# A change to a kernel

A Trainium2 kernel in raw Bass. Each change is traced through the code before it is run; then its result is given, and at the end why.

## The inputs

The reference program's inputs, by name, type and shape:

~~~text
x: float32 [4, 1024, 256]
ctx_1024: float32 [4, 77, 256]
mask_BxSxS2_bk1: bool [4, 1024, 77]
L0_attn_Wq: float32 [256, 256]
L0_attn_bq: float32 [256]
L0_attn_Wk: float32 [256, 256]
L0_attn_bk: float32 [256]
L0_attn_Wv: float32 [256, 256]
L0_attn_bv: float32 [256]
L0_attn_Wo: float32 [256, 256]
L0_attn_bo: float32 [256]
L0_attn_W_cross: float32 [16, 16, 16]
L0_attn_shift_weights: float32 [16, 8]
L0_attn_gate: float32 [16]
L0_xattn_Wq: float32 [256, 256]
L0_xattn_Wk: float32 [256, 256]
L0_xattn_Wv: float32 [256, 256]
L0_xattn_Wo: float32 [256, 256]
L0_ffn_w_gate: int32 [768, 256]
L0_ffn_w_up: int32 [768, 256]
L0_ffn_w_down: int32 [256, 768]
~~~

## The kernel

This version passes the check below. Parts that the changes do not touch are left out, as marked.

~~~python
from contextlib import ExitStack
import concourse.bass as bass
from concourse import mybir
F32 = mybir.dt.float32
F32R = mybir.dt.float32r
BF16 = mybir.dt.bfloat16
I32 = mybir.dt.int32
U8 = mybir.dt.uint8
ALU = mybir.AluOpType
ACT = mybir.ActivationFunctionType
AX = mybir.AxisListType.X
P = 128
# ... lines 13 to 15 left out
SLOTS = 6
Q_RUNS = ((0, 0, 3), (3, 0, 2), (5, 0, 1))
K_RUNS = ((0, 0, 3), (3, 1, 2), (5, 2, 1))
def need(eng, semaphore, count):
    if count > 0:
        eng.wait_ge(semaphore, count)
def program(nc, x, ctx_t, mask_t, Wq, bq, Wk_t, bk, Wv_t, bv, Wo_t, bo, W_cross, shift_w, gate,
            xWq, xWk, xWv, xWo, gate_t, up_t, down_t, out):
    B, S, D = x.shape
    S2 = ctx_t.shape[2]
    H, HD = W_cross.shape[0], W_cross.shape[1]
    MS = shift_w.shape[1]
    HID = gate_t.shape[1]
    KT = D // P
    HT = HID // P
    CH = 512
    J = CH // P
    G = B * H // HG
    GB = H // HG
    HP = P // HD
    SK = 80
    R = SLOTS * HD
    RM = R + 2
    MR = 96
    VW = 2 * HD
    VC = HD + 1
    NKT = S // P
    NB = 3
    SCALE = float(HD) ** -0.5
    WSCALE = 1.0 / 127.0
    NCH = B * S // CH
    DT = S * H // P
    assert (D, HD, S, S2 <= SK, HG * VW, NCH) == (256, 16, 1024, True, P, 2 * B)
    def dram(name, shape, dt):
        return nc.dram_tensor(name, shape, dt, kind="Internal").ap()
    qk3 = dram("qk3", (2, B, KT, 3, P, S), BF16)
    vs = dram("vs", (G, P, NKT, VC * HG), F32)
    rd3 = dram("rd3", (B, 3, H, S), BF16)
    xq3 = dram("xq3", (B, KT, 3, P, S), BF16)
    xk3 = dram("xk3", (KT, 3, P, B * SK), BF16)
    od2 = dram("od2", (G, HG, 2, HD, S), F32)
    rdn2 = dram("rdn2", (G * HG, S), F32)
    xv = x.rearrange("b (h j p) d -> (b h) p j d", j=J, p=P)
    ov = out.rearrange("b (h j p) d -> (b h) p j d", j=J, p=P)
    root = ExitStack()
    with root:
        side = ["left"]
        def sb(scope, name, shape, dt=F32):
            return scope.enter_context(nc.sbuf_tensor(name, shape, dt, side=side[0]))
        def sem(name):
            return root.enter_context(nc.semaphore(name))
        def sems(name, n):
            return [sem(f"{name}{i}") for i in range(n)]
        bank = [root.enter_context(nc.psum_tensor(f"bank{i}", [P, 512], F32)) for i in range(8)]
# ... lines 70 to 84 left out
        xres = sb(root, "xres", [P, NCH, J, D])
        wo = sb(root, "wo", [P, KT, D])
        xwq = sb(root, "xwq", [P, KT, D])
        xwo = sb(root, "xwo", [P, KT, D])
        bo_b = sb(root, "bo_b", [P, D])
        vx = sb(root, "vx", [SK, B, H, VW])
        NSUM = J + 7
        def moments(v, s_sum, c, src, stat, mom, ve, sign=1.0):
            for j in range(J):
                nc.vector.bn_stats(stat[:, j], src[:, j]).then_inc(s_sum, 1)
            v.wait_ge(s_sum, NSUM * c + J)
            even, odd = stat[:, :, 1], stat[:, :, 4]
            nc.vector.tensor_tensor(mom[:, 1], even, odd, ALU.add).then_inc(s_sum, 1)
            nc.vector.tensor_tensor(mom[:, 2], even, odd, ALU.subtract).then_inc(s_sum, 1)
            nc.vector.tensor_tensor(mom[:, 3], stat[:, :, 2], stat[:, :, 5], ALU.add).then_inc(s_sum, 1)
            v.wait_ge(s_sum, NSUM * c + J + 3)
            nc.vector.tensor_scalar(mom[:, 0], mom[:, 1], 0.5 * sign, None, ALU.mult).then_inc(s_sum, 1)
            nc.vector.scalar_tensor_tensor(mom[:, 4], mom[:, 2], 0.25, mom[:, 2], ALU.mult, ALU.mult).then_inc(s_sum, 1)
            nc.vector.tensor_scalar(mom[:, 5], mom[:, 3], 1.0 / D, EPS, ALU.mult, ALU.add).then_inc(s_sum, 1)
            v.wait_ge(s_sum, NSUM * c + J + 6)
            nc.vector.tensor_tensor(ve, mom[:, 4], mom[:, 5], ALU.add).then_inc(s_sum, 1)
# ... lines 106 to 113 left out
        qkv = root.enter_context(ExitStack())
        wq = sb(qkv, "wq", [P, 2, KT, D], F32R)
        wk = sb(qkv, "wk", [P, 2, KT, D], F32R)
        wv = sb(qkv, "wv", [P, 2, KT, D], F32R)
        qkb = sb(qkv, "qkb", [P, 2, KT])
        bv_b = sb(qkv, "bv_b", [P, D])
        n_q = sb(qkv, "n_q", [P, KT, D])
        n_k = sb(qkv, "n_k", [P, KT, D])
        n_v = sb(qkv, "n_v", [P, KT, D])
        bq_c = sb(qkv, "bq_c", [P, KT])
        wc = sb(qkv, "wc", [P, KT, HD])
        sw = sb(qkv, "sw", [P, KT, MS])
        gt = sb(qkv, "gt", [P, KT])
        ge = sb(qkv, "ge", [P, KT])
        gs = sb(qkv, "gs", [P, 2, KT])
        blk = sb(qkv, "blk", [P, P])
        tau = sb(qkv, "tau", [P, MS, P])
        mix = sb(qkv, "mix", [P, KT, P])
        ablk = sb(qkv, "ablk", [P, KT, P])
        trif = sb(qkv, "trif", [P, 2, P])
        self_ = sb(qkv, "self_", [3 * H, KT, P])
        stat = sb(qkv, "a_stat", [P, 2, J, 6])
# ... lines 136 to 141 stand in the diff
        rest = sb(qkv, "a_rest", [P, 4, CH])
        vst = sb(qkv, "a_vst", [P, 2, GB, J, VC, HG])
        xwk = sb(qkv, "xwk", [P, KT, D])
        xwv = sb(qkv, "xwv", [P, KT, D])
        ctx = sb(qkv, "ctx", [P, KT, B * S2])
# ... lines 147 to 153 stand in the diff
        s_ctx = sem("a_ctx")
        s_later = sem("a_later")
        s_g = sem("a_g")
        s_con = sem("a_con")
        s_a = sem("a_a")
        s_v = sem("a_v")
        s_ab = sem("a_ab")
        s_fold = sem("a_fold")
        s_wqh = sem("a_wqh")
        s_wh = sem("a_wh")
        s_wl = sem("a_wl")
        s_kl = sem("a_kl")
        s_cx = sem("a_cx")
        s_vx = sem("a_vx")
        s_kh = sem("a_kh")
        s_kp = sem("a_kp")
        s_sum = sem("a_sum")
        s_pow = sem("a_pow")
        s_xn = sem("a_xn_")
        s_tr = sem("a_tr")
        s_xh = sem("a_xh")
        s_xt = sem("a_xt")
        s_qk = sem("a_qk")
        s_hi = sem("a_hi")
        s_r = sem("a_r")
        s_m = sem("a_m")
        s_lo = sem("a_lo")
        s_vm = sem("a_vm")
        s_ve = sem("a_ve_")
        so = sems("a_so", 2)
# ... lines 184 to 210 stand in the diff
                sp.dma_start(dst[:], src.rearrange("(t p) n -> p t n", p=P)).then_inc(s_later, 16)
            sp.dma_start(bo_b[:], bo.rearrange("(a n) -> a n", a=1).to_broadcast([P, D])).then_inc(s_later, 16)
            def chunk(c):
# ... lines 214 to 220 stand in the diff
                             vst[:, u].rearrange("p g j d h -> p g (j d h)")).then_inc(vo[u], 16)
                if c == 1:
                    for o in range(KT):
                        sp.wait_ge(s_kp, 3 * KT)
                        sp.dma_start(xk3[o].rearrange("c p s -> p c s"),
                                     kp[:, o].rearrange("p c b s -> p c (b s)")).then_inc(ko, 16)
                if c in (3, 4):
                    for w in range(2):
                        sp.wait_ge(so[w], 64)
                        sp.wait_ge(vo[w], 16)
                    sp.wait_ge(s_set, c - 2)
                    load_self(sp, c - 3)
            for c in range(NCH):
                chunk(c)
            for u in range(2):
                sp.wait_ge(so[u], 64 * B)
                sp.wait_ge(vo[u], 16 * B)
            sp.wait_ge(ko, 16 * KT)
            sp.wait_ge(s_later, 16 * 4)
        def qkv_gpsimd(g):
            nc.gpsimd.memset(blk[:], 1.0).then_inc(s_g, 1)
            nc.gpsimd.memset(tau[:], 0.0).then_inc(s_g, 1)
            nc.gpsimd.memset(ident[:], 0.0).then_inc(s_g, 1)
            nc.gpsimd.memset(mhalf[:], -0.5).then_inc(s_g, 1)
            g.wait_ge(s_g, 4)
            nc.gpsimd.affine_select(out=blk[:], in_=blk[:], compare_op=ALU.is_ge, fill=0.0,
                                    base=0, pattern=[[-HD, HP], [0, HD]], channel_multiplier=1).then_inc(s_g, 1)
            nc.gpsimd.affine_select(out=tau[:], in_=tau[:], compare_op=ALU.not_equal, fill=1.0,
                                    base=0, pattern=[[-1, MS], [1, P]], channel_multiplier=-1).then_inc(s_g, 1)
            nc.gpsimd.affine_select(out=ident[:], in_=ident[:], compare_op=ALU.not_equal, fill=1.0,
                                    base=0, pattern=[[-1, P]], channel_multiplier=1).then_inc(s_g, 1)
            g.wait_ge(s_g, 7)
            nc.gpsimd.affine_select(out=blk[:], in_=blk[:], compare_op=ALU.is_ge, fill=0.0,
                                    base=HD - 1, pattern=[[HD, HP], [0, HD]], channel_multiplier=-1).then_inc(s_g, 1)
            g.wait_ge(s_g, 8)
# ... lines 256 to 267 stand in the diff
                                    base=0, pattern=[[1, P]], channel_multiplier=-1).then_inc(s_con, 1)
            for part in range(3):
                nc.gpsimd.affine_select(out=self_[:], in_=self_[:], compare_op=ALU.not_equal, fill=1.0,
# ... lines 271 to 279 stand in the diff
                nc.gpsimd.tensor_scalar(negid[:, h, :], ident[0:MR, 0:SK], NEG, None, ALU.mult).then_inc(s_con, 1)
            nc.gpsimd.tensor_copy(identb[:], ident[:]).then_inc(s_con, 1)
            nc.gpsimd.tensor_copy(sel[:], self_[:]).then_inc(s_con, 1)
            g.wait_ge(s_con, 10 + 3 * HG + 2)
            g.wait_ge(s_kl, 2)
            def low(c, n):
# ... lines 286 to 293 stand in the diff
                if c + 2 < NCH:
                    power1(g, c + 2)
                low(c, 2)
                low(c, 3)
            g.wait_ge(s_lo, 4 * NCH)
        def power1(g, c):
# ... lines 300 to 316 stand in the diff
                    nc.vector.tensor_tensor(xnt[:, c % 2, 1, k], bank[TB[k]][:], xnt[:, c % 2, 0, k].bitcast(F32),
                                            ALU.subtract).then_inc(s_xt, 1)
            def split(c, n):
                u = c % 2
                v.wait_ge(s_hi, 4 * c + n + 1)
                need(v, s_lo, 4 * (c - 1) + n + 1)
# ... lines 323 to 328 stand in the diff
            nc.vector.reciprocal(ge[:], ge[:]).then_inc(s_v, 1)
            v.wait_ge(s_v, 2)
# ... lines 331 to 336 stand in the diff
                    if s == 0:
                        nc.vector.tensor_scalar(mix[:, t, :], tau[:, 0, :], sw[:, t, 0:1], None, ALU.mult).then_inc(s_v, 1)
                    else:
                        v.wait_ge(s_v, n - KT + 1)
                        nc.vector.scalar_tensor_tensor(mix[:, t, :], tau[:, s, :], sw[:, t, s:s + 1],
                                                       mix[:, t, :], ALU.mult, ALU.add).then_inc(s_v, 1)
                    n += 1
            for t in range(KT):
                v.wait_ge(s_v, n - KT + 1)
                nc.vector.tensor_scalar(mix[:, t, :], mix[:, t, :], gs[:, 1, t:t + 1], None, ALU.mult).then_inc(s_v, 1)
                n += 1
            for t in range(KT):
                v.wait_ge(s_v, n - KT + 1)
                nc.vector.scalar_tensor_tensor(
                    mix[:, t, :].rearrange("p (h g) -> p h g", h=HP),
                    wc[:, t:t + 1, :].to_broadcast([P, HP, HD]), gs[:, 0, t:t + 1],
                    mix[:, t, :].rearrange("p (h g) -> p h g", h=HP), ALU.mult, ALU.add).then_inc(s_v, 1)
                n += 1
            for t in range(KT):
                v.wait_ge(s_v, n - KT + 1 + t)
# ... lines 357 to 368 stand in the diff
                ps = bank[CTXK[o]][:, 0:B * S2].rearrange("p (b s) -> p b s", b=B)
                v.wait_ge(s_kh, o + 1)
                nc.vector.tensor_tensor(kr[:, o], ps, kp[:, o, 2, :, 0:S2], ALU.subtract).then_inc(s_kp, 1)
                v.wait_ge(s_kp, 3 * o + 1)
# ... lines 373 to 379 stand in the diff
                if c + 1 < NCH:
                    turned_low(c + 1)
                if c + 2 < NCH:
# ... lines 383 to 390 stand in the diff
                    for i in range(2):
                        m = nc.vector.tensor_tensor(
                            vst[:, c % 2, :, 2 * w + i, 0:HD].rearrange("p g d h -> p g h d"),
                            bank[VB[w]][:, i * D:(i + 1) * D].rearrange("p (g h d) -> p g h d", g=GB, h=HG),
                            bv_b[:].rearrange("p (g h d) -> p g h d", g=GB, h=HG), ALU.add)
                    m.then_inc(s_ve, 1)
# ... lines 397 to 408 stand in the diff
            nc.scalar.activation(wv[:, 0], n_v[:], ACT.Identity).then_inc(s_wh, 1)
            def turned(c):
                need(a, s_vm, 2 * (c - 1))
# ... lines 412 to 434 stand in the diff
                                     bias=qkb[:, n // KT, n % KT:n % KT + 1]).then_inc(s_hi, 1)
            def middle(c, n):
                a.wait_ge(s_r, 4 * c + n + 1)
                nc.scalar.activation(parts[:, c % 2, n, part_at(n, 1)], rest[:, n], ACT.Identity).then_inc(s_m, 1)
            a.wait_ge(s_a, 2)
            for c in range(NCH):
                need(a, so[c % 2], 64 * (c // 2))
                high(c, 0)
                high(c, 1)
                middle(c, 0)
                if c + 1 < NCH:
                    turned(c + 1)
                high(c, 2)
                middle(c, 1)
# ... lines 449 to 454 stand in the diff
                for k in range(KT):
                    need(t, s_xt, KT * (c - 1) + k + 1)
                    for j in range(J):
                        m = nc.tensor.transpose(bank[TB[k]][:, j * P:(j + 1) * P],
                                                xn[:, c % 2, j, k * P:(k + 1) * P], ident[:])
                    m.then_inc(s_tr, 1)
            def values(c, w):
                need(t, s_ve, 2 * (c - 1) + w + 1)
                if c == 0:
                    t.wait_ge(s_kp, 3 * KT)
                for i in range(2):
                    tok = slice((2 * w + i) * P, (2 * w + i + 1) * P)
# ... lines 467 to 472 stand in the diff
            for k in range(KT):
                for o in range(KT):
                    m = nc.tensor.matmul(bank[FOLD[k]][:, o * P:(o + 1) * P],
# ... lines 476 to 512 stand in the diff
                    if n == 1 and c + 1 < NCH:
                        turn(c + 1)
                values(c, 0)
                values(c, 1)
            t.wait_ge(s_xt, KT * NCH)
            t.wait_ge(s_r, 4 * (NCH - 1) + 1)
        def self_plan():
            mx_units, st_units, sets = [], [], []
            for half in range(2):
                for r in range(4):
                    if half:
                        mx_units += [(half, 1, r, h, 1, 0, 512, False) for h in range(HG)]
                    hb = HG // (r + 1)
                    mx_units += [(half, 2 * half, r, h, hb, half * 512, (r + 1) * P, True)
                                 for h in range(0, HG, hb)]
            for half in range(2):
                for kt in range(4 * half + 4):
                    diag = kt >= 4 * half
                    q0 = (kt % 4) * P if diag else 0
# ... lines 532 to 560 left out
        stq, stk, va = [], [], []
        def place_self(scope, n):
            for i in range(len(stq), len(stq) + n):
                stq.append(sb(scope, f"stq{i}", [P, 2, HG, 512], BF16))
                stk.append(sb(scope, f"stk{i}", [P, HG, S], BF16))
# ... lines 566 to 575 left out
        s_set = sem("b_set")
# ... lines 577 to 588 left out
        def self_constants(g, i0, i1):
            for i in range(i0, i1):
                nc.gpsimd.memset(stk[i][R:RM], -1.0).then_inc(s_set, 1)
            g.wait_ge(s_set, i1)
        def load_self(eng, g):
            b, i, n = g // GB, g % GB, g % NB
            heads = slice(HG * (i % 2), HG * (i % 2 + 1))
            for slot, first, number in Q_RUNS:
                for c in range(2):
                    eng.dma_start(stq[n][HD * slot:HD * (slot + number), c],
                                  qk3[0, b, i // 2, first:first + number, :, c * 512:(c + 1) * 512]
                                  .rearrange("c (r h) s -> (c r) h s", h=HP)[:, heads]).then_inc(ld[n], 16)
            for slot, first, number in K_RUNS:
                eng.dma_start(stk[n][HD * slot:HD * (slot + number)],
                              qk3[1, b, i // 2, first:first + number]
                              .rearrange("c (r h) s -> (c r) h s", h=HP)[:, heads]).then_inc(ld[n], 16)
            eng.dma_start(va[n][:].rearrange("p n d h -> p n (d h)"), vs[g]).then_inc(ld[n], 16)
        def self_sync(sp):
            def maxima(g, c):
                sp.wait_ge(s_mxe, g * NMX + ring.index(("t", c)) + 1)
                for t in range(2):
                    sp.dma_start(stq[g % NB][R + t:R + t + 1, c].rearrange("a h q -> a (h q)"),
                                 mrow[16 * t:16 * (t + 1), g % 2, c]).then_inc(md[g % 2][c], 16)
            def store(g):
                b, i = g // GB, g % GB
                sp.wait_ge(s_u, 2 * g + 2)
                for h in range(HG):
                    row = HD * (HG * (i % 2) + h)
                    sp.dma_start(oall[row:row + HD, b, i // 2],
                                 u_out[h * VW:h * VW + HD, g % 2]).then_inc(us[g % 2], 16)
                    row = S // DT * (HG * i + h)
                    sp.dma_start(den[row:row + S // DT, b],
                                 u_out[h * VW + HD:h * VW + VC, g % 2]
# ... lines 622 to 638 left out
        def self_gpsimd(g):
# ... lines 640 to 645 left out
            for c in range(NCH):
                nc.gpsimd.tensor_tensor(xres[:, c], xres[:, c], bo_b[:, None, :].to_broadcast([P, J, D]),
# ... lines 648 to 650 left out
        def self_vector(v, first):
# ... lines 652 to 665 left out
            def parts_of_max(g, c, N):
# ... lines 667 to 674 left out
                nc.vector.tensor_tensor(mt[:, c, 1], m, mt[:, c, 0], ALU.subtract).then_inc(s_mt, 1)
# ... lines 676 to 688 left out
        def self_scalar(a):
            def outputs(g, c):
# ... lines 691 to 693 left out
                nc.scalar.activation(u_out[:, g % 2, c * 512:(c + 1) * 512], bank[PVB[c]][:],
                                     ACT.Identity).then_inc(s_u, 1)
            for i in range(2, NB):
                a.wait_ge(s_set, i + 1)
# ... lines 698 to 710 left out
        def self_tensor(t, first):
            def maxima(g, n):
# ... lines 713 to 724 left out
                for h in range(hb):
                    mm = nc.tensor.matmul(dst[:, h * w:(h + 1) * w],
                                          stq[i][0:R, half, h0 + h, r * P:(r + 1) * P],
                                          stk[i][0:R, h0 + h, k0:k0 + w],
# ... lines 729 to 733 left out
            def scores(g, u):
# ... lines 735 to 740 left out
                for h in range(hb):
                    mm = nc.tensor.matmul(dst[:, h * n:(h + 1) * n],
                                          stk[i][0:RM, h0 + h, kt * P:(kt + 1) * P], stq[i][0:RM, half, h0 + h, q0:q0 + n],
# ... lines 744 to 748 left out
            def products(g, s):
# ... lines 750 to 753 left out
                for h in range(HG):
                    mm = nc.tensor.matmul(bank[PVB[half]][h * VW:h * VW + VC, q0:512], va[g % NB][:, kt, :, h],
# ... lines 756 to 764 left out
            t.wait_ge(s_set, NB)
# ... lines 766 to 808 left out
        def shares(v, b):
# ... lines 810 to 814 left out
            for part in range(2):
                v.wait_ge(s_rd, n + 2 * part + 1)
                nc.vector.tensor_copy(r3[:, q, part], den[:, b]).then_inc(s_rd, 1)
                v.wait_ge(s_rd, n + 2 * part + 2)
                if part == 0:
                    nc.vector.tensor_tensor(den[:, b], den[:, b], r3[:, q, 0], ALU.subtract).then_inc(s_rd, 1)
                else:
                    nc.vector.tensor_tensor(r3[:, q, 2], den[:, b], r3[:, q, 1], ALU.subtract).then_inc(s_rd, 1)
        def spread(t, c, k):
# ... lines 824 to 827 left out
            nc.tensor.matmul(bank[EB if c < N_EARLY else BB[k]][:], sel[:, k], rd[:, b, u * CH:(u + 1) * CH],
                             start=True, stop=True).then_inc(s_bc, 1)
        def quotients(v, c, k):
            b, u = c // 2, c % 2
            v.wait_ge(s_bc, KT * c + k + 1)
            o = oall[:, b, k, u * CH:(u + 1) * CH]
            nc.vector.tensor_tensor(o, bank[EB if c < N_EARLY else BB[k]][:], o, ALU.mult).then_inc(s_on, 1)
        def project2(t, c):
            t.wait_ge(s_on, KT * (c + 1))
            for w in range(2):
                need(t, s_x1, 2 * (c - 1) + w + 1)
                for i in range(2):
                    for k in range(KT):
                        mm = nc.tensor.matmul(bank[OB[w]][:, i * D:(i + 1) * D],
                                              oall[:, c // 2, k, (c % 2) * CH + (2 * w + i) * P:(c % 2) * CH + (2 * w + i + 1) * P], wo[:, k],
                                              start=(k == 0), stop=(k == KT - 1))
                mm.then_inc(s_pj, 1)
        def sums2(v, c):
            u = c % 3
            v.wait_ge(s_xb, c + 1)
            for w in range(2):
                v.wait_ge(s_pj, 2 * c + w + 1)
                x_ = xres[:, c, 2 * w:2 * w + 2].rearrange("p j d -> p (j d)")
# ... lines 851 to 853 left out
            moments(v, cs_sum, c, xres[:, c], cstat[:, u], cmom[:, u], cve[:, u], -1.0)
        def power2(g, c):
# ... lines 856 to 860 left out
            nc.gpsimd.tensor_tensor(cneg[:, u], cmom[:, u, 0], crstd[:, u], ALU.mult).then_inc(cs_nm, 1)
# ... lines 862 to 880 left out
        def mid_sync(sp):
            def store_queries(c, n):
                b, u = c // 2, c % 2
                sp.wait_ge(cs_lo, KT * c + n + 1)
                sp.dma_start(xq3[b, n, :, :, u * CH:(u + 1) * CH].rearrange("c p s -> p c s"),
                             cparts[:, u, n]).then_inc(cso[u], 16)
            load_later(sp)
            store_shares(sp, B - 1)
            load_shares(sp, B - 1)
# ... lines 890 to 896 left out
            for w in range(2):
                sp.wait_ge(cso[w], 16 * KT * B)
        def mid_gpsimd(g):
            def low(c, n):
                g.wait_ge(cs_m, KT * c + n + 1)
                nc.gpsimd.tensor_tensor(cparts[:, c % 2, n, 2], crest[:, n], cparts[:, c % 2, n, 1],
                                        ALU.subtract).then_inc(cs_lo, 1)
# ... lines 904 to 910 left out
        def mid_vector(v):
            def split(c, n):
                v.wait_ge(cs_hi, KT * c + n + 1)
                need(v, cs_lo, KT * (c - 1) + n + 1)
                nc.vector.scalar_tensor_tensor(crest[:, n], bank[QB[n]][:], SCALE, cparts[:, c % 2, n, 0],
                                               ALU.mult, ALU.subtract).then_inc(cs_r, 1)
            shares(v, B - 1)
# ... lines 918 to 928 left out
        def mid_scalar(a):
            def normalise(c):
                a.wait_ge(cs_nm, c + 1)
                need(a, cs_tr, KT * (c - 1))
                for j in range(J):
                    nc.scalar.activation(cxn[:, c % 2, j], xres[:, c, j], ACT.Identity,
                                         scale=crstd[:, c % 3, j:j + 1],
                                         bias=cneg[:, c % 3, j:j + 1]).then_inc(cs_xn, 1)
            def turned(c):
                need(a, cs_q, KT * (c - 1))
                for k in range(KT):
                    a.wait_ge(cs_tr, KT * c + k + 1)
                    nc.scalar.activation(cxnt[:, c % 2, k], bank[TB2[k]][:], ACT.Identity).then_inc(cs_xt, 1)
            def middle(c, n):
                a.wait_ge(cs_r, KT * c + n + 1)
                nc.scalar.activation(cparts[:, c % 2, n, 1], crest[:, n], ACT.Identity).then_inc(cs_m, 1)
# ... lines 945 to 947 left out
            for c in range(NCH):
                need(a, cso[c % 2], 16 * KT * (c // 2))
                for n in range(KT):
                    a.wait_ge(cs_q, KT * c + n + 1)
                    nc.scalar.activation(cparts[:, c % 2, n, 0], bank[QB[n]][:], ACT.Identity, scale=SCALE).then_inc(cs_hi, 1)
# ... lines 953 to 960 left out
        def mid_tensor(t):
            def turn(c):
                t.wait_ge(cs_xn, J * (c + 1))
                for k in range(KT):
                    need(t, cs_xt, KT * (c - 1) + k + 1)
                    for j in range(J):
                        mm = nc.tensor.transpose(bank[TB2[k]][:, j * P:(j + 1) * P],
                                                 cxn[:, c % 2, j, k * P:(k + 1) * P], ident[:])
                    mm.then_inc(cs_tr, 1)
# ... lines 970 to 974 left out
            turn(0)
            for c in range(NCH):
# ... lines 977 to 986 left out
                if c + 1 < NCH:
                    turn(c + 1)
# ... lines 989 to 1025 left out
        def load_later(sp):
            sp.wait_ge(s_u, 2 * G)
            for slot, first, number in K_RUNS:
                for o in range(KT):
                    sp.dma_start(xstk[HD * slot:HD * (slot + number), o * HP:(o + 1) * HP]
                                 .rearrange("p h b s -> p h (b s)"),
                                 xk3[o, first:first + number].rearrange("c (r h) s -> (c r) h s", h=HP)).then_inc(s_kx, 16)
            sp.dma_start(mku[0:S2], mask_t).then_inc(s_mu, 16)
            sp.wait_ge(s_pad, 2)
            sp.dma_start(mk[S2:MR].rearrange("p b s -> p (b s)").rearrange("p (n s) -> p n s", s=512),
                         ones[S2:MR, None, :].to_broadcast([MR - S2, B * S // 512, 512])).then_inc(xs_set, 16)
            sp.dma_start(xstk[R:RM].rearrange("p h b s -> p (h b s)").rearrange("p (n s) -> p n s", s=512),
                         minus[:, None, :].to_broadcast([2, H * B * SK // 512, 512])).then_inc(xs_set, 16)
# ... lines 1039 to 1046 left out
        def ffn_weight_high(a, x):
# ... lines 1048 to 1050 left out
            nc.scalar.activation(i.bitcast(F32), i, ACT.Identity, scale=WSCALE).then_inc(s_ff, 1)
            a.wait_ge(s_ff, 2 * x + 1)
            nc.scalar.activation(piece((wg, wu, wd)[n][:, 0], j), i.bitcast(F32), ACT.Identity).then_inc(s_ff, 1)
        def ffn_weight_low(g, x):
# ... lines 1055 to 1057 left out
            nc.gpsimd.tensor_tensor(piece(w[:, 1], j), iw[:, n % 2, j * PW:(j + 1) * PW].bitcast(F32),
                                    piece(w[:, 0], j).bitcast(F32), ALU.subtract).then_inc(s_fl, 1)
        def masks(a):
            a.wait_ge(s_mu, 16)
            nc.scalar.activation(mk[0:S2], mku[0:S2], ACT.Identity).then_inc(s_mk, 1)
        def load_cross(sp, g):
            b, i = g // GB, g % GB
            for slot, first, number in Q_RUNS:
                for c in range(2):
                    sp.dma_start(xstq[i][HD * slot:HD * (slot + number), c],
                                 xq3[b, i // 2, first:first + number, :, c * 512:(c + 1) * 512]
                                 .rearrange("c (r h) s -> (c r) h s", h=HP)
                                 [:, HG * (i % 2):HG * (i % 2 + 1)]).then_inc(xld[i], 16)
        def cross_sync(sp, first):
            def maxima(g, c):
                sp.wait_ge(xs_mxe, g * NMX2 + ring2.index(("t", c)) + 1)
                for t in range(2):
                    sp.dma_start(xstq[g % GB][R + t:R + t + 1, c].rearrange("a h q -> a (h q)"),
# ... lines 1076 to 1114 left out
        def cross_vector(v, first):
            def item(g, n):
# ... lines 1117 to 1126 left out
                if r == 3:
# ... lines 1128 to 1131 left out
                    nc.vector.tensor_tensor(xmt[:, half, 1], top, xmt[:, half, 0], ALU.subtract).then_inc(xs_mt, 1)
# ... lines 1133 to 1147 left out
        def cross_scalar(a):
            def outputs(g, c):
# ... lines 1150 to 1152 left out
                nc.scalar.activation(xu[:, g % 2, c * 512:(c + 1) * 512], bank[PVB[c]][:],
                                     ACT.Identity).then_inc(xs_u, 1)
# ... lines 1155 to 1167 left out
        def cross_tensor(t, first):
            def maxima(g, n):
# ... lines 1170 to 1180 left out
                for h in range(HG):
                    nc.tensor.matmul(dst[:, h * SK:(h + 1) * SK], xstq[i][0:R, m // 4, h, m % 4 * P:(m % 4 + 1) * P],
                                     xstk[0:R, i * HG + h, b], start=(h == 0), stop=False, skip_group_check=True)
                nc.tensor.matmul(dst[:, 0:HG * SK], mk[:, b, m * P:(m + 1) * P], negid[:].rearrange("k h l -> k (h l)"),
                                 start=False, stop=True, skip_group_check=True).then_inc(xs_mxf, 1)
            def scores(g, u):
# ... lines 1187 to 1192 left out
                q = slice(half * 512, half * 512 + 512)
                at = (i * HG + h) * B * SK + b * SK
                cols = min(P, H * B * SK - at)
                nc.tensor.matmul(dst[0:cols, :], xstk[:].rearrange("p h b s -> p (h b s)")[0:RM, at:at + cols],
                                 xstq[i][0:RM, half, h], start=True, stop=False, skip_group_check=True)
                nc.tensor.matmul(dst[0:cols, :], negid[:].rearrange("k h l -> k (h l)")[:, 0:cols], mk[:, b, q],
                                 start=False, stop=True, skip_group_check=True).then_inc(xs_st, 1)
            def products(g, half):
# ... lines 1201 to 1203 left out
                for h in range(HG):
                    mm = nc.tensor.matmul(bank[PVB[half]][h * VW:(h + 1) * VW, :], vx[:, b, i * HG + h],
# ... lines 1206 to 1258 left out
        def load_ffn(sp, c, ks=range(KT)):
# ... lines 1260 to 1262 left out
            for k in ks:
                sp.dma_start(oin2[:, u, k], od2[b * GB + 2 * k:b * GB + 2 * k + 2, :, 0, :, u * CH:(u + 1) * CH]
                             .rearrange("g h r t -> (g h) r t")).then_inc(eld[u], 16)
                sp.dma_start(din2[:, u, k], rdn2[b * H + HP * k:b * H + HP * (k + 1), None, u * CH:(u + 1) * CH]
                             .to_broadcast([HP, HD, CH])).then_inc(eld[u], 16)
        def quotients3(g, c):
            u = c % 2
            g.wait_ge(eld[u], 64 * (c // 2 + 1))
            nc.gpsimd.tensor_tensor(oin2[:, u], oin2[:, u], din2[:, u], ALU.mult).then_inc(es_on, 1)
# ... lines 1272 to 1282 left out
        def normalise3(v, c):
# ... lines 1284 to 1286 left out
            for j in range(J):
                nc.vector.tensor_scalar(exn[:, u, j], xres[:, c, j], emom[:, u, 0, j:j + 1], erstd[:, u, j:j + 1],
                                        ALU.subtract, ALU.mult).then_inc(es_xn, 1)
# ... lines 1290 to 1299 left out
        def ffn_sync(sp):
# ... lines 1301 to 1309 left out
            for u in range(2):
                sp.wait_ge(yd[u], 16 * B)
        def ffn_gpsimd(g):
            def hidden_low(c, h):
                g.wait_ge(es_hh, HT * c + h + 1)
                nc.gpsimd.tensor_tensor(ht[:, c % 2, 1, h], hf[:, h % 2], ht[:, c % 2, 0, h].bitcast(F32),
                                        ALU.subtract).then_inc(es_hl, 1)
# ... lines 1317 to 1331 left out
        def ffn_vector(v):
            def hidden(c, h):
# ... lines 1334 to 1337 left out
                nc.vector.tensor_tensor(hf[:, h % 2], bank[5 + 2 * (h % 2)][:], sg[:, h % 2], ALU.mult).then_inc(es_h, 1)
                v.wait_ge(es_h, HT * c + h + 1)
                nc.vector.tensor_copy(ht[:, c % 2, 0, h], hf[:, h % 2]).then_inc(es_hh, 1)
            def turned_low(c):
                for k in range(KT):
                    v.wait_ge(es_xh, KT * c + k + 1)
                    nc.vector.tensor_tensor(exnt[:, c % 2, 1, k], bank[TB2[k]][:], exnt[:, c % 2, 0, k].bitcast(F32),
                                            ALU.subtract).then_inc(es_xt, 1)
# ... lines 1346 to 1370 left out
        def ffn_scalar(a):
            def turned(c):
                need(a, es_gu, HT * (c - 1))
                for k in range(KT):
                    a.wait_ge(es_tr, KT * c + k + 1)
                    nc.scalar.activation(exnt[:, c % 2, 0, k], bank[TB2[k]][:], ACT.Identity).then_inc(es_xh, 1)
# ... lines 1377 to 1393 left out
        def ffn_tensor(t):
            def turn(c):
                t.wait_ge(es_xn, J * (c + 1))
                for k in range(KT):
                    need(t, es_xt, KT * (c - 1) + k + 1)
                    for j in range(J):
                        mm = nc.tensor.transpose(bank[TB2[k]][:, j * P:(j + 1) * P],
                                                 exn[:, c % 2, j, k * P:(k + 1) * P], ident[:])
                    mm.then_inc(es_tr, 1)
# ... lines 1403 to 1637 left out
~~~

## The check

Each version is built for the chip and then run in the instruction-level simulator with its race detector on. The run must end, and the outputs must be finite and agree with the reference within bounds. A version can fail by a data race, a semaphore race, a deadlock, NaN or inf, wrong values, a read of memory that it has not written, or a refusal by the build. The simulator fills memory that was never written with NaN and refuses most reads of bytes that still belong to an earlier tile.

## Change 1, to the kernel above

~~~diff
--- before.py
+++ after.py
@@ -136,6 +136,7 @@
         mom = sb(qkv, "a_mom", [P, 2, 6, J])
         ve = sb(qkv, "a_ve", [P, 2, J])
         rstd = sb(qkv, "a_rstd", [P, 2, J])
+        negm = sb(qkv, "a_negm", [P, 2, J])
         xn = sb(qkv, "a_xn", [P, 2, J, D])
         xnt = sb(qkv, "a_xnt", [P, 2, 2, KT, CH], F32R)
         parts = sb(qkv, "a_parts", [P, 2, 4, 3, CH], BF16)
@@ -147,7 +148,9 @@
         kp = sb(qkv, "kp", [P, KT, 3, B, SK], BF16)
         kr = sb(qkv, "kr", [P, KT, B, S2])
         ldx = sems("a_ldx", NCH)
+        s_gate = sem("a_gate")
         s_small = sem("a_small")
+        s_nm = sem("a_nm")
         s_wq = sem("a_wq")
         s_wk = sem("a_wk")
         s_wv = sem("a_wv")
@@ -184,27 +187,30 @@
         vo = sems("a_vo", 2)
         ko = sem("a_ko")
         TB, QKB, VB = (0, 1), (2, 3, 4, 5), (6, 7)
-        FOLD, CTXK, CTXV = (2, 3, 4), (5, 6), (7, 5)
-        N_SMALL = 2 + 2 * KT
+        FOLD, CTXK, CTXV = (4, 5), (6, 7), (2, 3)
+        FOLDB = bank[FOLD[1]][:, D:D + KT]
+        N_SMALL = 2 + KT
         def part_at(n, part):
-            return part if n < KT else 2 - part
+            return 2 - part if n < KT else part
         def qkv_sync(sp):
-            sp.dma_start(wc[:], W_cross.rearrange("(t h) f g -> (h f) t g", t=KT)).then_inc(s_small, 16)
+            sp.dma_start(xres[:, 0], xv[0]).then_inc(ldx[0], 16)
+            for t in range(KT):
+                hs = slice(t * HP, (t + 1) * HP)
+                with nc.allow_non_contiguous_dma(reason="gates on partitions, a few words"):
+                    sp.dma_start(gt[:, t:t + 1],
+                                 gate[hs].rearrange("(h a b) -> h a b", a=1, b=1).to_broadcast([HP, HD, 1])).then_inc(s_gate, 16)
             for t in range(KT):
                 hs = slice(t * HP, (t + 1) * HP)
                 sp.dma_start(sw[:, t, :], shift_w[hs, None, :].to_broadcast([HP, HD, MS])).then_inc(s_small, 16)
-                with nc.allow_non_contiguous_dma(reason="gates on partitions, a few words"):
-                    sp.dma_start(gt[:, t:t + 1],
-                                 gate[hs].rearrange("(h a b) -> h a b", a=1, b=1).to_broadcast([HP, HD, 1])).then_inc(s_small, 16)
+            sp.dma_start(wc[:], W_cross.rearrange("(t h) f g -> (h f) t g", t=KT)).then_inc(s_small, 16)
             with nc.allow_non_contiguous_dma(reason="biases on partitions, a few hundred words"):
                 sp.dma_start(bq_c[:], bq.rearrange("(t p) -> p t", p=P)).then_inc(s_small, 16)
-            sp.dma_start(xres[:, 0], xv[0]).then_inc(ldx[0], 16)
-            with nc.allow_non_contiguous_dma(reason="biases on partitions, a few hundred words"):
-                sp.dma_start(qkb[:, 1, :], bk.rearrange("(t p) -> p t", p=P)).then_inc(s_wk, 16)
-            sp.dma_start(bv_b[:], bv.rearrange("(a n) -> a n", a=1).to_broadcast([P, D])).then_inc(s_wv, 16)
             sp.dma_start(ctx[:], ctx_t.rearrange("(t p) b s -> p t (b s)", p=P)).then_inc(s_ctx, 16)
             sp.dma_start(xwk[:], xWk.rearrange("(t p) n -> p t n", p=P)).then_inc(s_ctx, 16)
             sp.dma_start(xwv[:], xWv.rearrange("(t p) n -> p t n", p=P)).then_inc(s_ctx, 16)
+            with nc.allow_non_contiguous_dma(reason="biases on partitions, a few hundred words"):
+                sp.dma_start(qkb[:, 0, :], bk.rearrange("(t p) -> p t", p=P)).then_inc(s_wk, 16)
+            sp.dma_start(bv_b[:], bv.rearrange("(a n) -> a n", a=1).to_broadcast([P, D])).then_inc(s_wv, 16)
             for c in range(2, NCH):
                 sp.dma_start(xres[:, c], xv[c]).then_inc(ldx[c], 16)
             for dst, src in ((wo, Wo_t), (xwq, xWq), (xwo, xWo)):
@@ -214,7 +220,7 @@
                 b, u = c // 2, c % 2
                 for n in range(4):
                     sp.wait_ge(s_lo, 4 * c + n + 1)
-                    sp.dma_start(qk3[n // KT, b, n % KT, :, :, u * CH:(u + 1) * CH].rearrange("c p s -> p c s"),
+                    sp.dma_start(qk3[1 - n // KT, b, n % KT, :, :, u * CH:(u + 1) * CH].rearrange("c p s -> p c s"),
                                  parts[:, u, n]).then_inc(so[u], 16)
                 sp.wait_ge(s_ve, 2 * c + 2)
                 sp.dma_start(vs[b * GB:(b + 1) * GB, :, u * J:(u + 1) * J].rearrange("g p j c -> p g (j c)"),
@@ -256,12 +262,16 @@
             def weight_low(raw, w, which):
                 g.wait_ge(s_wh, which + 1)
                 nc.gpsimd.tensor_tensor(w[:, 1], raw[:], w[:, 0].bitcast(F32), ALU.subtract).then_inc(s_kl, 1)
+            nc.gpsimd.memset(kp[:], 0.0).then_inc(s_con, 1)
+            power1(g, 0)
+            nc.gpsimd.memset(vx[:], 0.0).then_inc(s_con, 1)
+            g.wait_ge(s_con, 2)
+            nc.gpsimd.memset(vx[0:S2, :, :, HD:VW], 1.0).then_inc(s_con, 1)
+            weight_low(n_k, wk, 0)
+            weight_low(n_v, wv, 1)
             nc.gpsimd.memset(trif[:], 0.0).then_inc(s_con, 1)
             nc.gpsimd.memset(self_[:], 0.0).then_inc(s_con, 1)
-            nc.gpsimd.memset(vx[:], 0.0).then_inc(s_con, 1)
-            nc.gpsimd.memset(kp[:], 0.0).then_inc(s_con, 1)
-            g.wait_ge(s_con, 4)
-            nc.gpsimd.memset(vx[0:S2, :, :, HD:VW], 1.0).then_inc(s_con, 1)
+            g.wait_ge(s_con, 5)
             nc.gpsimd.affine_select(out=trif[:, 0, :], in_=trif[:, 0, :], compare_op=ALU.is_ge, fill=NEG,
                                     base=0, pattern=[[-1, P]], channel_multiplier=1).then_inc(s_con, 1)
             nc.gpsimd.affine_select(out=trif[:, 1, :], in_=trif[:, 1, :], compare_op=ALU.is_ge, fill=NEG,
@@ -271,9 +281,7 @@
                                         base=-H * part, pattern=[[-HP, KT], [-1, HP], [0, HD]],
                                         channel_multiplier=1).then_inc(s_con, 1)
                 g.wait_ge(s_con, 8 + part)
-            power1(g, 0)
-            weight_low(n_k, wk, 0)
-            weight_low(n_v, wv, 1)
+            power1(g, 1)
             for h in range(HG):
                 nc.gpsimd.tensor_copy(tri_q[:, h, :], trif[:, 0, :]).then_inc(s_con, 1)
                 nc.gpsimd.tensor_copy(tri_k[:, h, :], trif[:, 1, :]).then_inc(s_con, 1)
@@ -286,8 +294,6 @@
                 g.wait_ge(s_m, 4 * c + n + 1)
                 nc.gpsimd.tensor_tensor(parts[:, c % 2, n, part_at(n, 2)], rest[:, n], parts[:, c % 2, n, part_at(n, 1)],
                                         ALU.subtract).then_inc(s_lo, 1)
-            self_constants(g, 0, 2)
-            power1(g, 1)
             for c in range(NCH):
                 low(c, 0)
                 low(c, 1)
@@ -300,17 +306,13 @@
             g.wait_ge(s_sum, NSUM * (c + 1))
             need(g, s_xn, J * (c - 1))
             nc.gpsimd.tensor_tensor(rstd[:, c % 2], ve[:, c % 2], mhalf[:], ALU.pow).then_inc(s_pow, 1)
+            g.wait_ge(s_pow, c + 1)
+            nc.gpsimd.tensor_tensor(negm[:, c % 2], mom[:, c % 2, 0], rstd[:, c % 2], ALU.mult).then_inc(s_nm, 1)
         def qkv_vector(v):
             def stats1(c):
                 v.wait_ge(ldx[c], 16)
-                moments(v, s_sum, c, xres[:, c], stat[:, c % 2], mom[:, c % 2], ve[:, c % 2])
-            def normalise1(c):
-                u = c % 2
-                v.wait_ge(s_pow, c + 1)
-                need(v, s_tr, KT * (c - 1))
-                for j in range(J):
-                    nc.vector.tensor_scalar(xn[:, u, j], xres[:, c, j], mom[:, u, 0, j:j + 1], rstd[:, u, j:j + 1],
-                                            ALU.subtract, ALU.mult).then_inc(s_xn, 1)
+                need(v, s_nm, c - 1)
+                moments(v, s_sum, c, xres[:, c], stat[:, c % 2], mom[:, c % 2], ve[:, c % 2], -1.0)
             def turned_low(c):
                 for k in range(KT):
                     v.wait_ge(s_xh, KT * c + k + 1)
@@ -323,6 +325,9 @@
                 nc.vector.scalar_tensor_tensor(rest[:, n], bank[QKB[n]][:], qkb[:, n // KT, n % KT:n % KT + 1],
                                                parts[:, u, n, part_at(n, 0)], ALU.add, ALU.subtract).then_inc(s_r, 1)
             nc.vector.memset(vst[:].rearrange("p u g j d h -> p (u g j) d h")[:, :, HD], 1.0)
+            for i in range(2):
+                nc.vector.memset(stk[i][R:RM], -1.0).then_inc(s_set, 1)
+            stats1(0)
             v.wait_ge(s_a, 1)
             nc.vector.tensor_scalar(ge[:], ge[:], 1.0, None, ALU.add).then_inc(s_v, 1)
             v.wait_ge(s_v, 1)
@@ -331,6 +336,7 @@
             nc.vector.tensor_scalar(gs[:, 0, :], ge[:], SCALE, None, ALU.mult).then_inc(s_v, 1)
             nc.vector.tensor_scalar(gs[:, 1, :], ge[:], -SCALE, SCALE, ALU.mult, ALU.add).then_inc(s_v, 1)
             v.wait_ge(s_g, 8)
+            v.wait_ge(s_small, 16 * N_SMALL)
             n = 4
             for s in range(MS):
                 for t in range(KT):
@@ -357,12 +363,6 @@
                 nc.vector.tensor_tensor(ablk[:, t, :].rearrange("p (g h) -> p h g", h=HP),
                                         mix[:, t, :].rearrange("p (h g) -> p h g", h=HP),
                                         blk[:].rearrange("p (h g) -> p h g", h=HP), ALU.mult).then_inc(s_ab, 1)
-            stats1(0)
-            normalise1(0)
-            for k in range(KT):
-                v.wait_ge(s_wqh, k + 1)
-                nc.vector.tensor_tensor(wq[:, 1, k], bank[FOLD[k]][:, 0:D], wq[:, 0, k].bitcast(F32),
-                                        ALU.subtract).then_inc(s_wl, 1)
             turned_low(0)
             stats1(1)
             for o in range(KT):
@@ -373,7 +373,10 @@
                 nc.vector.tensor_copy(kp[:, o, 1, :, 0:S2], kr[:, o]).then_inc(s_kp, 1)
                 v.wait_ge(s_kp, 3 * o + 2)
                 nc.vector.tensor_tensor(kp[:, o, 0, :, 0:S2], kr[:, o], kp[:, o, 1, :, 0:S2], ALU.subtract).then_inc(s_kp, 1)
-            normalise1(1)
+            for k in range(KT):
+                v.wait_ge(s_wqh, k + 1)
+                nc.vector.tensor_tensor(wq[:, 1, k], bank[FOLD[k]][:, 0:D], wq[:, 0, k].bitcast(F32),
+                                        ALU.subtract).then_inc(s_wl, 1)
             for c in range(NCH):
                 split(c, 0)
                 split(c, 1)
@@ -383,8 +386,6 @@
                     stats1(c + 2)
                 split(c, 2)
                 split(c, 3)
-                if c + 2 < NCH:
-                    normalise1(c + 2)
                 need(v, vo[c % 2], 16 * (c // 2))
                 for w in range(2):
                     v.wait_ge(s_vm, 2 * c + w + 1)
@@ -397,12 +398,20 @@
         def qkv_scalar(a):
             def view(w):
                 return w.rearrange("(t p) n -> p t n", p=P)
-            a.dma_start(n_q[:], view(Wq)).then_inc(s_wq, 16)
             a.dma_start(n_k[:], view(Wk_t)).then_inc(s_wk, 16)
             a.dma_start(n_v[:], view(Wv_t)).then_inc(s_wv, 16)
+            a.dma_start(n_q[:], view(Wq)).then_inc(s_wq, 16)
             a.dma_start(xres[:, 1], xv[1]).then_inc(ldx[1], 16)
-            a.wait_ge(s_small, 16 * N_SMALL)
+            a.wait_ge(s_gate, 16 * KT)
             nc.scalar.activation(ge[:], gt[:], ACT.Exp, scale=-1.0).then_inc(s_a, 1)
+            def normalise1(c):
+                u = c % 2
+                a.wait_ge(s_nm, c + 1)
+                need(a, s_tr, KT * (c - 1))
+                for j in range(J):
+                    nc.scalar.activation(xn[:, u, j], xres[:, c, j], ACT.Identity, scale=rstd[:, u, j:j + 1],
+                                         bias=negm[:, u, j:j + 1]).then_inc(s_xn, 1)
+            normalise1(0)
             a.wait_ge(s_wk, 32)
             nc.scalar.activation(wk[:, 0], n_k[:], ACT.Identity).then_inc(s_wh, 1)
             a.wait_ge(s_wv, 32)
@@ -412,23 +421,23 @@
                 for k in range(KT):
                     a.wait_ge(s_tr, KT * c + k + 1)
                     nc.scalar.activation(xnt[:, c % 2, 0, k], bank[TB[k]][:], ACT.Identity).then_inc(s_xh, 1)
-            a.wait_ge(s_fold, 1)
-            for k in range(KT):
-                nc.scalar.activation(wq[:, 0, k], bank[FOLD[k]][:, 0:D], ACT.Identity).then_inc(s_wqh, 1)
-            a.wait_ge(s_cx, 1)
-            nc.scalar.activation(qkb[:, 0, :], bank[FOLD[2]][:, 0:KT], ACT.Identity).then_inc(s_a, 1)
             turned(0)
-            a.wait_ge(s_con, 5)
+            a.wait_ge(s_con, 3)
             for o in range(KT):
-                a.wait_ge(s_cx, 1 + o + 1)
+                a.wait_ge(s_cx, o + 1)
                 nc.scalar.activation(kp[:, o, 2, :, 0:S2],
                                      bank[CTXK[o]][:, 0:B * S2].rearrange("p (b s) -> p b s", b=B),
                                      ACT.Identity).then_inc(s_kh, 1)
             for i in range(2):
-                a.wait_ge(s_cx, 1 + KT + i + 1)
+                a.wait_ge(s_cx, KT + i + 1)
                 nc.scalar.activation(vx[0:S2, 2 * i:2 * i + 2, :, 0:HD],
                                      bank[CTXV[i]][0:S2, :].rearrange("p (b h d) -> p b h d", b=2, h=H),
                                      ACT.Identity).then_inc(s_vx, 1)
+            a.wait_ge(s_fold, 2)
+            for k in range(KT):
+                nc.scalar.activation(wq[:, 0, k], bank[FOLD[k]][:, 0:D], ACT.Identity).then_inc(s_wqh, 1)
+            nc.scalar.activation(qkb[:, 1, :], FOLDB, ACT.Identity).then_inc(s_a, 1)
+            normalise1(1)
             def high(c, n):
                 a.wait_ge(s_qk, 4 * c + n + 1)
                 nc.scalar.activation(parts[:, c % 2, n, part_at(n, 0)], bank[QKB[n]][:], ACT.Identity,
@@ -449,6 +458,8 @@
                 high(c, 3)
                 middle(c, 2)
                 middle(c, 3)
+                if c + 2 < NCH:
+                    normalise1(c + 2)
         def qkv_tensor(t):
             def turn(c):
                 t.wait_ge(s_xn, J * (c + 1))
@@ -467,6 +478,21 @@
                     m = cut_products(bank[VB[w]][:, i * D:(i + 1) * D],
                                      [(xnt[:, c % 2, :, k, tok], wv[:, :, k]) for k in range(KT)])
                 m.then_inc(s_vm, 1)
+            t.wait_ge(s_g, 8)
+            turn(0)
+            t.wait_ge(s_ctx, 16 * 3)
+            for o in range(KT):
+                for k in range(KT):
+                    m = nc.tensor.matmul(bank[CTXK[o]][:, 0:B * S2], xwk[:, k, o * P:(o + 1) * P], ctx[:, k],
+                                         start=(k == 0), stop=(k == KT - 1))
+                m.then_inc(s_cx, 1)
+            for i in range(2):
+                for bb in range(2):
+                    b = 2 * i + bb
+                    for k in range(KT):
+                        m = nc.tensor.matmul(bank[CTXV[i]][0:S2, bb * D:(bb + 1) * D], ctx[:, k, b * S2:(b + 1) * S2],
+                                             xwv[:, k], start=(k == 0), stop=(k == KT - 1))
+                m.then_inc(s_cx, 1)
             t.wait_ge(s_ab, KT)
             t.wait_ge(s_wq, 16)
             t.wait_ge(s_small, 16 * N_SMALL)
@@ -476,37 +502,19 @@
                                          n_q[:, o, k * P:(k + 1) * P], ablk[:, o, :], start=True, stop=True)
             m.then_inc(s_fold, 1)
             for o in range(KT):
-                m = nc.tensor.matmul(bank[FOLD[2]][:, o:o + 1], ablk[:, o, :], bq_c[:, o:o + 1],
+                m = nc.tensor.matmul(FOLDB[:, o:o + 1], ablk[:, o, :], bq_c[:, o:o + 1],
                                      start=True, stop=True)
-            m.then_inc(s_cx, 1)
-            t.wait_ge(s_g, 8)
-            turn(0)
-            t.wait_ge(s_ctx, 16 * 3)
-            for o in range(KT):
-                for k in range(KT):
-                    m = nc.tensor.matmul(bank[CTXK[o]][:, 0:B * S2], xwk[:, k, o * P:(o + 1) * P], ctx[:, k],
-                                         start=(k == 0), stop=(k == KT - 1))
-                m.then_inc(s_cx, 1)
-            for i in range(2):
-                if i:
-                    t.wait_ge(s_kp, 1)
-                for bb in range(2):
-                    b = 2 * i + bb
-                    for k in range(KT):
-                        m = nc.tensor.matmul(bank[CTXV[i]][0:S2, bb * D:(bb + 1) * D], ctx[:, k, b * S2:(b + 1) * S2],
-                                             xwv[:, k], start=(k == 0), stop=(k == KT - 1))
-                m.then_inc(s_cx, 1)
-            t.wait_ge(s_wl, KT)
-            t.wait_ge(s_a, 2)
+            m.then_inc(s_fold, 1)
+            t.wait_ge(s_kl, 2)
+            t.wait_ge(s_vx, 2)
             for c in range(NCH):
                 t.wait_ge(s_xt, KT * (c + 1))
                 for n in range(4):
                     need(t, s_r, 4 * (c - 1) + n + 1)
                     if c == 0 and n == KT:
-                        t.wait_ge(s_kl, 2)
-                    if c == 0 and n == 3:
-                        t.wait_ge(s_vx, 2)
-                    w_ = (wq, wk)[n // KT]
+                        t.wait_ge(s_wl, KT)
+                        t.wait_ge(s_a, 2)
+                    w_ = (wk, wq)[n // KT]
                     m = cut_products(bank[QKB[n]][:],
                                      [(w_[:, :, k, (n % KT) * P:(n % KT + 1) * P], xnt[:, c % 2, :, k]) for k in range(KT)])
                     m.then_inc(s_qk, 1)
~~~

### Trace

1. The diff in order.
 - Adds `negm` [P,2,J] and semaphores `s_gate`, `s_nm`.
 - Banks: `FOLD` 4,5; `CTXK` 6,7; `CTXV` 2,3; `FOLDB` is bank 5, columns 256:258. `N_SMALL` becomes 4.
 - `part_at`, the index of `qk3` and the halves of `qkb` swap q with k.
 - Sync loads are reordered, with the gates on `s_gate`.
 - GpSimd: `kp`, `vx`, weight lows and `power1` move; `self_constants(g, 0, 2)` goes; `power1` also makes `negm`.
 - Vector: loses `normalise1`, gains the `stk` memsets and an `s_small` wait; `stats1(0)` moves up and the `wq` lows move down.
 - Scalar: gains `normalise1`; the fold copies move after the context copies.
 - Tensor: turn and context products precede the folds; the key products precede the query products.

2. Do q and k stay paired? For n=0,1, `(wk, wq)[n // KT]` gives wk, the bias is `qkb[:, 0]` (bk), `part_at` reverses and the store goes to `qk3[1]`. For n=2,3 it is wq, `qkb[:, 1]` (folded bq), direct order, `qk3[0]`. Formerly q was direct and k reversed, so the loads by `Q_RUNS` and `K_RUNS` see the same layout.

3. Load counts. `s_small` receives two sw, one wc, one bq_c: 64 = 16*4. `s_gate` receives 32 = 16*KT, and Scalar waits for that before Exp. Vector formerly inherited sw and wc through `s_a`; it now has `v.wait_ge(s_small, 16 * N_SMALL)` ahead of the first `mix`. Earlier Vector instructions read only `ge`. `s_wk` and `s_wv` still total 32 each. Vector's reads of `bv_b` follow `s_vm`, behind Tensor's `s_kl` 2, GpSimd's `s_wh` 2 and Scalar's `s_wv` 32.

4. `s_con`: kp 1, vx 2, wait 2, ones 3, trif and self_ 4 and 5, wait 5, two selects 7, three parts 8 to 10 with waits `8 + part`. The later total `10 + 3 * HG + 2` still fits. Scalar's wait for 3 covers the kp zeros and both vx memsets. All these increments are GpSimd's.

5. Who writes `negm` before its read? `moments` gives 4+3+3+1 = 11 increments, matching `NSUM` = J+7. With sign -1, `mom[:, 0]` is minus the mean. GpSimd raises to the power, waits `s_pow` c+1, then multiplies; Scalar waits `s_nm` c+1. So xn = x*rstd - mean*rstd, the old value up to rounding.

6. Slot reuse of that group.
 - `stats1(2)` overwrites slot 0 after `s_nm` >= 1, when `power1(0)` has finished reading mom and ve.
 - `power1(2)` overwrites rstd and negm after `s_xn` >= 4, normalise of 0.
 - `power1(7)` waits `s_xn` 24, chunks 0 to 5, so slot 1's reader, chunk 5, is done.
 - `normalise1(2)` needs `s_tr` 2, the transposes of chunk 0.
 - The self phase writes xres on GpSimd, and Scalar now reads xres. GpSimd's closing wait for `s_lo` 32 rests on Scalar's chunk-7 middles, which follow the last normalise.

7. Can the start lock? Vector does `stats1(0)` from ldx[0] alone. GpSimd does `power1(0)`, Scalar `normalise1(0)`, Tensor `turn(0)`. Scalar then converts wk and wv, freeing GpSimd's `weight_low`, and does `turned(0)`. Vector builds ablk with no Tensor input, then `turned_low(0)` and `stats1(1)`, which frees `power1(1)`. Tensor does the context products, Scalar copies them, Vector finishes kp. Folds need only `s_ab`, `s_wq`, `s_small`. Scalar copies the folds and runs `normalise1(1)` before `high(0, 0)`, so Tensor's `turn(1)` at n=1 gets `s_xn` 8. `s_wl` 2 comes from Vector before its loop. No cycle.

8. Middle trip c=3. Scalar finishes its highs and middles, then waits `s_nm` 6 for chunk 5; GpSimd runs `power1(5)` after `low(3, 1)`, and Vector did `stats1(5)` before `split(3, 2)`. Tensor wants chunk 5 only inside c=4. In the last trips, c=6 and 7, the guard `c + 2 < NCH` stops both sides.

9. PSUM writes. Banks 2,3 hold the value context; Tensor waits `s_vx` 2 before key products. Banks 6,7 hold key context; `values(0, w)` waits `s_kp` 6, after Vector's last read. Banks 4,5 hold the folds; before n=2 Tensor waits `s_wl` 2 and `s_a` 2, covering Vector's and Scalar's reads. Removing the `s_kp` 1 wait is sound because `CTXV` no longer shares a bank with `CTXK`.

10. PSUM reads of bank 5. The bias matmuls complete before `s_fold` 2, and Scalar waits for 2. After its second wq copy (`s_wqh` 2) Scalar reads `FOLDB` in bank 5, while Vector, released by that same 2, may read `bank[FOLD[1]][:, 0:D]`. Nothing orders these two reads; the old code had the bias in its own bank. The Trainium skill's PSUM page says colliding reads in one bank and quadrant raise an error on silicon, even at disjoint columns. As a data race in memory there is none: both only read, and columns 0:256 and 256:258 are disjoint. Whether the detector counts a read against a read is not shown. This stays open.

11. The `stk` memsets: Vector writes rows 96:98 in bf16, a legal start partition. `s_set` 1 and 2 are now Vector's, in order, and sync waits `s_set` 1 and 2 in chunks 3 and 4. The third slot's memset by GpSimd, at a call in left-out lines, belongs to the self phase, behind `s_lo` 32, hence behind Vector's work. `load_self` writes rows 0:96 only.

12. Operands: Scalar scale and bias are [P,1] fp32 in SBUF; GpSimd touches no PSUM. `negm` adds 32 bytes per partition.

13. Weighing: dependencies, counts and numerics all close. The riskiest new access is Scalar's read of `FOLDB` beside Vector's read of bank 5; writes around it are closed by `t.wait_ge(s_wl, KT)` and `t.wait_ge(s_a, 2)`, but the read pair is not. If a check counts reads against reads, the failure would be a bank conflict. The likelier forecast is a pass, with that reservation.

Verdict before the run: it passes the check (chance of passing: 64 in 100).

### Result

The version failed with a data race.

~~~text
PsumBankConflict: PSUM bank conflict (core 0): DVE READ(bank5) and the earlier Activation READ(bank5) both use PSUM bank 5, partitions 0-31, and nothing orders them: the earlier instruction is Activation instruction #20 and engine DVE is only synchronized with Activation instructions through #19.
Prior Instruction I-2718 : ACT Activation out=[dt.float32@qkb_set+2:[[4, 128], [1, 2]]] in=[dt.float32@bank5_set+256:[[512, 128], [1, 2]], 0, 1, 0] func=ActivationFunctionType.Identity  update:S[a_a]++1
Current Instruction I-886 : DVE TensorTensor wait:S[a_wqh]>=2 out=[dt.float32r@wq_set+768:[[1024, 128], [1, 256]]] in=[dt.float32@bank5_set:[[512, 128], [1, 256]], dt.float32@wq_set+256:[[1024, 128], [1, 256]]] op=AluOpType.subtract  update:S[a_wl]++1
~~~

## Trying a fix

Step 10 found this fault: Activation #20 is the `FOLDB` read of bank 5, and DVE's wait `S[a_wqh]>=2` reaches only #19, the second `wq` copy. Issuing the `FOLDB` read before both copies puts it under the existing waits, with no new semaphore.

~~~diff
--- before.py
+++ after.py
@@ -435,7 +435,7 @@
                                      ACT.Identity).then_inc(s_vx, 1)
             a.wait_ge(s_fold, 2)
+            nc.scalar.activation(qkb[:, 1, :], FOLDB, ACT.Identity).then_inc(s_a, 1)
             for k in range(KT):
                 nc.scalar.activation(wq[:, 0, k], bank[FOLD[k]][:, 0:D], ACT.Identity).then_inc(s_wqh, 1)
-            nc.scalar.activation(qkb[:, 1, :], FOLDB, ACT.Identity).then_inc(s_a, 1)
             normalise1(1)
             def high(c, n):
~~~

The second `s_wqh` increment now follows every Scalar read of bank 5, so Vector's subtraction at `s_wqh` 2 is ordered. The bias matmuls are still covered by `s_fold` 2, and `s_a` still totals 2 after Exp. No count, wait or space changes. The printed pairs on `TB`, `CTXK` and `QKB` already have Vector waiting for Scalar's last read. A fault hidden later, in self-phase lines that are left out, remains the main risk; a pass is likely. Chance of passing: 85 in 100.

The patched version passed the check.

The run confirms that the patched version passes; it was not run on a chip. The patch cures the fault. Vector's bank 4 subtraction now also follows the bias copy, which it did not need; placing that copy between the two `wq` copies would avoid this. The forecast's "every Scalar read of bank 5" is false: `high(c, 3)` reads bank 5 later, behind Tensor's `s_wl` wait and `s_qk`.

## Why change 1 failed

The rule is on the Trainium skill's PSUM page: two engines on one bank and quadrant at once collide, reads against reads included, even at disjoint columns. Before the change the bias had bank 4, and Vector's `wq` subtractions read banks 2 and 3. On a chip, an overlap would raise `PSUM_COLLISION` and mostly return wrong data. Whether these two instructions overlap in time on a chip was not tested.

The trace in hindsight. Step 10 found the exact pair and wrote "Nothing orders these two reads", then dropped it: "As a data race in memory there is none", "This stays open". The PSUM page cited in that step includes ScalarE-read with VectorE-read and disjoint columns. Together with `FOLDB` sharing `bank[FOLD[1]]` and the missing wait, that made the pair a fault by the chip's rules and should have turned the forecast. The printed description of the check does not name bank conflicts; the result shows that it reports one as a data race.

Step 13 ranks an unordered pair as a reservation under a pass, and its "dependencies, counts and numerics all close" contradicts step 10. Step 9 rightly closes the later matmul writes through `s_wl` and `s_a`, but those waits sit on Tensor and order nothing between the two reads. The patched version bears this out: it leaves those waits alone and passes by reordering Scalar's instructions. Steps 3, 4, 5 and 6 hold on the deciding counts: `N_SMALL` 4, `s_con` 10 after the parts, `NSUM` 11, `s_xn` 24 for `power1(7)`. Step 3's "Earlier Vector instructions read only `ge`" is false: `stats1(0)` now runs before the first `mix` and reads `xres`, `stat` and `mom`. That is harmless, since none of these is loaded under `s_small` and `stats1(0)` waits for `ldx[0]`. Step 11's "behind Vector's work" does not follow from `s_lo` 32 alone: `s_lo` 32 follows Vector's `stk` memsets and its last split, but not its last additions into `vst`.

To carry over. When a change packs a second result into a PSUM bank, list every access to that bank, reads and writes alike, and require an ordering, by a wait or a chain of waits, between any two accesses on different engines that touch the same 32-partition quadrant. Reads against reads and disjoint columns are included; different quadrants of one bank are not. A read issued after the increment that releases the other engine is not covered by it.
